# A change to a kernel

A Trainium2 kernel in Tile. Each change is traced through the code before it is run; then its result is given, and at the end why.

## The inputs

From the reference program:

~~~python
kernel_name = 'mk_gnn_preln_d1_gnn_r8_4bba0d'
~~~

The reference program's inputs, by name, type and shape:

~~~text
x: float32 [12500, 128]
src: int32 [400000]
dst: int32 [400000]
edge_attr_20: float32 [400000, 20]
edge_weight: float32 [400000]
L0_gnn_W_in2f: float32 [128, 128]
L0_gnn_W_f1: float32 [128, 20]
L0_gnn_b_f1: float32 [128]
L0_gnn_W_f2: float32 [128, 128]
L0_gnn_b_f2: float32 [128]
L0_gnn_W_o1: float32 [128, 128]
L0_gnn_b_o1: float32 [128]
L0_gnn_W_o2: float32 [128, 128]
L0_gnn_b_o2: float32 [128]
~~~

## The kernel

This version passes the check below. Parts that the changes do not touch are left out, as marked.

~~~python
import math
from contextlib import ExitStack
import concourse.bass as bass
import concourse.tile as tile
from concourse import mybir
from concourse._compat import with_exitstack
from concourse.masks import make_identity
F32 = mybir.dt.float32
BF = mybir.dt.bfloat16
I32 = mybir.dt.int32
F16 = mybir.dt.float16
AF = mybir.ActivationFunctionType
# ... lines 13 to 15 left out
PSUM = bass.MemoryType.PSUM
P = 128
EPS = 1e-5
ALPHA, MU = 0.01, 2.5
ZS = MU * (1.0 - ALPHA) * math.sqrt(2.0)
GC = (1.0 - ALPHA) / ZS
LIN = ALPHA / GC
SUP = 8
GRP = 4
WIN = 42
PARTS = (59, 59, 59, 59, 48, 37, 27, 20, 16, 7)
SENT_LAST = 2
BUFS = 3
SIGMA = 5.8
ROW = P + 1
BIG = 2047.0
ZP = 128
# ... lines 33 to 53 left out
):
    nc = tc.nc
    N, D = x.shape
    R, E = f_t.shape
    NT = E // P
    assert D == P and E % P == 0
    NB = (N + P - 1) // P
# ... lines 61 to 63 left out
    def bin_rows(t, b, n):
        return t[b * P:(b + n) * P, :].rearrange("(b p) f -> p b f", p=P)
    sups = chunks(NT, SUP)
    NS = len(sups)
    PER = SUP // GRP
    NG = (NT + GRP - 1) // GRP
    eps_of, left = [], NS
    for n in PARTS:
        n = min(n, left)
        if n:
            eps_of.append((NS - left, n))
            left -= n
    if left:
        eps_of[-1] = (eps_of[-1][0], eps_of[-1][1] + left)
    EPOCHS = len(eps_of)
    CAP, ZMIN = [], []
    for a, n in eps_of:
        mean = n * SUP * P * P / N
# ... lines 82 to 84 left out
    assert all(c <= CAP[k % BUFS] for k, c in enumerate(CAP)) and (EPOCHS - 1) // BUFS < GRP
    Q = [c // P for c in CAP]
    ROWS = 2 * max(Q)
    SPAN = [ROWS // q for q in Q]
    assert all(NB * c < 1 << 24 and c < BIG - 1 for c in CAP)
    const = ctx.enter_context(tc.tile_pool(name="const", bufs=1))
    dram = ctx.enter_context(tc.tile_pool(name="dram", bufs=1, space=bass.MemoryType.DRAM))
    h_dram = dram.tile([N + P, 3 * D], BF, name="h_dram")
    rel_dram = dram.tile([1, E], BF, name="rel_dram")
    stores = [dram.tile([NB * CAP[k], ROW], F32, name=f"buf{k}") for k in range(min(BUFS, EPOCHS))]
# ... lines 95 to 132 stand in the diff
    lh = const.tile([P, 2, NC], F32, name="lh")
    EARLY = eps_of[-SENT_LAST][0]
# ... lines 135 to 141 stand in the diff
    w_sb = const.tile([P, NT], F32, name="w_sb")
    base_i = const.tile([1, NG], I32, name="base_i")
    agg = const.tile([P, NB * P], F32, name="agg")
    w_in = const.tile([P, P], F32, name="w_in")
    w_f1 = const.tile([P, P], F32, name="w_f1")
    w_f2 = const.tile([P, P], F32, name="w_f2")
    b2 = const.tile([P, 1], F32, name="b2")
    b1 = const.tile([P, 1], F32, name="b1")
    bz = const.tile([P, 1], F32, name="bz")
    mark = const.tile([P, GRP], F32, name="mark")
    w_o1 = const.tile([P, P], F32, name="w_o1")
    w_o2 = const.tile([P, P], F32, name="w_o2")
    bo2 = const.tile([P, P], F32, name="bo2")
    CB = 2
    zero = const.tile([ZP, CB * max(c - z for c, z in zip(CAP[:BUFS], ZMIN)) * ROW // ZP], F32, name="zero")
    cleans = [(b, n) for b, n in chunks(NB - 1, CB)] + [(NB - 1, 1)]
    def clear(k, c, engine):
        b, n = cleans[c]
        if b == NB - 1:
            m = CAP[k] * ROW // ZP
            rows = bufs[k][b * CAP[k]:(b + 1) * CAP[k], :].rearrange("(p s) r -> p (s r)", p=ZP)
            for o, w in chunks(m, zero.shape[1]):
                engine.dma_start(rows[:, o:o + w], zero[:, :w])
            return None
        m = (CAP[k] - ZMIN[k]) * ROW // ZP
        rows = bufs[k][b * CAP[k]:(b + n) * CAP[k], :].rearrange("(b c) r -> b c r", c=CAP[k])[:, ZMIN[k]:, :]
        return engine.dma_start(rows.rearrange("b (p s) r -> p b (s r)", p=ZP),
                                zero[:, :n * m].rearrange("p (b m) -> p b m", b=n))
    HEAD = 4
    BY = 50
    x_sb = agg.rearrange("p (b d) -> p b d", d=D)
    mv = const.tile([P, NB, 2], F32, name="mv")
    rstd = const.tile([P, NB], F32, name="rstd")
    down = const.tile([P, NB], F32, name="down")
    def stats(pool, b):
        st = pool.tile([P, 6], F32, name="st")
# ... lines 178 to 185 stand in the diff
            for j in range(n):
                nc.scalar.activation(xn[:, j], x_sb[:, b + j, :], AF.Identity, scale=rstd[:, b + j:b + j + 1],
                                     bias=down[:, b + j:b + j + 1])
        def turned():
            pt = kept[0] = psum("pt")
            for j in range(n):
                nc.tensor.transpose(pt[:, j, :], xn[:, j], ident)
        def cut():
            nc.scalar.activation(xt[:, :n], kept[0][:, :n], AF.Relu)
        def product():
            ph = kept[0] = psum("ph")
            for j in range(n):
                nc.tensor.matmul(ph[:, j, :], xt[:, j, :], w_in, start=True, stop=True)
        def first_part():
            nc.scalar.activation(hs[:, :n, 0, :], kept[0][:, :n], AF.Copy)
            nc.vector.tensor_sub(left[:, :n], kept[0][:, :n], hs[:, :n, 0, :])
        def other_parts():
            nc.scalar.activation(hs[:, :n, 1, :], left[:, :n], AF.Copy)
            nc.vector.tensor_sub(hs[:, :n, 2, :], left[:, :n], hs[:, :n, 1, :])
            nc.sync.dma_start(h_dram[b * P:(b + n) * P, :].rearrange("(b p) d -> p b d", p=P),
                              hs[:, :n].rearrange("p n k d -> p n (k d)"))
        kept = [None]
        return [normed, turned, cut, product, first_part, other_parts]
# ... lines 209 to 228 left out
    def bent(unit, po, ge, sm):
        w = width(unit)
        nc.vector.tensor_add(sm[:, :w], po[:, :w], ge[:, :w])
    def rest(unit, sm, py):
        b, n, rows = unit
        for j in range(n):
            nc.tensor.matmul(py[:rows, j, :], sm[:, j * P:j * P + rows], w_o2, start=True, stop=True)
    def stored(unit, py, xr, ys, queue):
        b, n, rows = unit
        nc.vector.tensor_add(ys[:rows, :n], py[:rows, :n], xr[:rows, :n, :])
        if rows == P:
            queue.dma_start(bin_rows(out, b, n), ys[:, :n])
        else:
            queue.dma_start(out[b * P:N, :], ys[:rows, 0])
    with tc.tile_pool(name="ld", bufs=4) as ld, \
            tc.tile_pool(name="edge", bufs=2) as edge, \
            tc.tile_pool(name="cnt", bufs=3) as cnt, \
            tc.tile_pool(name="msg", bufs=6) as msg, \
            tc.tile_pool(name="row", bufs=4) as rowp, \
            tc.tile_pool(name="ps2", bufs=2, space=PSUM) as ps2, \
            tc.tile_pool(name="ps1", bufs=1, space=PSUM) as ps1, \
            tc.manual_schedule(engines={ET.PE, ET.DVE, ET.Activation, ET.SP}):
        marks = ps1.tile([P, GRP * P], F32, name="irow_ps")
        irow_ps = marks[:, 0:P]
        NF = 4
# ... lines 254 to 260 stand in the diff
        def bank(name):
            return ps2.tile([P, GRP, P], F32, name="pg")
        def whole_bins(to, sf, si):
            nc.vector.tensor_copy(sf, si)
            nc.vector.tensor_scalar(to, sf, 1.0 / P, -(P - 1) / (2.0 * P), op0=ALU.mult, op1=ALU.add)
            nc.vector.tensor_scalar(to, to, ROUND, None, op0=ALU.add)
            nc.vector.tensor_scalar(to, to, -ROUND, None, op0=ALU.add)
        def head_of(c):
            a, n = c * CH, min(CH, NT - c * CH)
            s0, m = a // GRP, (n + GRP - 1) // GRP
            rw = rowp.tile([P, ROWS, ROW], F32, name="rw").rearrange("p q r -> p (q r)")
            di, si, rel = rw[:, 0:n].bitcast(I32), rw[:, CH:CH + n].bitcast(I32), rw[:, 2 * CH:2 * CH + n]
            sf = rw[:, 0:n]
            rb = parts_tile()[:, :, 0, :]
            z = 0 if c else FEW
            base_f = edge.tile([1, CH // GRP], F32, name="base_f")
            cells = [(j * P, min(P, n - j * P)) for j in range((n + P - 1) // P)]
            kept = [None]
            def fetched():
                nc.sync.dma_start(di, dst_col[:, a:a + n])
                nc.sync.dma_start(si, src_col[:, a:a + n])
            def based():
                nc.vector.tensor_copy(base_i[:, s0:s0 + m], di[0:1, 0:n:GRP])
                nc.vector.tensor_copy(base_f[:, :m], base_i[:, s0:s0 + m])
                if c == 0:
                    nc.vector.memset(base_f[:, :FEW // GRP], 0.0)
                nc.vector.tensor_copy(rel, di)
            def spread():
                pb = kept[0] = bank("pb")
# ... lines 290 to 292 left out
            def lowered():
                nc.vector.tensor_sub(rel, rel, kept[0].rearrange("p j e -> p (j e)")[:, :n])
            def turned():
                pd = kept[0] = bank("pd")
                for j, (o, w) in enumerate(cells):
                    nc.tensor.transpose(pd[:w, j, :], rel[:, o:o + w], ident)
            def written():
# ... lines 300 to 305 left out
                if w < P:
                    nc.scalar.activation(rb[:w, whole], kept[0][:w, whole], AF.Copy)
                    nc.sync.dma_start(rel_dram[0, (a + whole * P) * P:(a + n) * P].rearrange("(t e) -> t e", e=P),
# ... lines 309 to 312 left out
            def bounded():
                most = edge.tile([1, 1], F32, name="most")
                nc.vector.tensor_reduce(most, base_f[:, :early], op=ALU.max, axis=AX.X)
                nc.vector.tensor_scalar(bad[0:1, 2:3], most, float(HEAD * P - WIN), None, op0=ALU.is_gt)
                nc.vector.tensor_scalar(base_i[:, :early], base_f[:, :early], float(HEAD * P - WIN), None, op0=ALU.min)
            def binned():
                whole_bins(hi_f[:, a + z:a + n], sf[:, z:], si[:, z:])
            def placed():
                nc.vector.scalar_tensor_tensor(lo_b[:, a + z:a + n], hi_f[:, a + z:a + n], -float(P), sf[:, z:],
                                               op0=ALU.mult, op1=ALU.add)
            return dict(fetched=fetched, based=based, spread=spread, lowered=lowered, turned=turned, written=written,
                        limits=limits, bounded=bounded, binned=binned, placed=placed)
        one = head_of(0)
        ds = edge.tile([P, FEW], I32, name="ds", bufs=1)
        ss = edge.tile([P, FEW], I32, name="ss", bufs=1)
# ... lines 328 to 366 stand in the diff
            nc.sync.dma_start(bo2, b_o2.to_broadcast([P, P]))
        groups = [(t0 + a, g) for t0, nt in sups for a, g in chunks(nt, GRP)]
        flow, rest_of = [], list(range(EARLY, NS))
        start, gap = eps_of[1][0], (eps_of[5][0] - eps_of[1][0]) // (NS - EARLY)
        for s in range(EARLY):
            flow.append(s)
            if s >= start and (s - start) % gap == gap - 1 and rest_of:
                flow.append(rest_of.pop(0))
        flow += rest_of
        place_of = {s: i for i, s in enumerate(flow)}
        seq = [s * PER + i for s in flow for i in range(PER) if s * PER + i < NG]
# ... lines 378 to 381 left out
        epoch = [k for k, (a, n) in enumerate(eps_of) for _ in range(n)]
        first = {a * PER: k for k, (a, n) in enumerate(eps_of)}
        loaded, onehot, bins_of, slots, hidden, taken = {}, {}, {}, {}, {}, {}
        def load(s):
            if s >= NS:
                return
            t0, nt = sups[s]
            e0, n = t0 * P, nt * P
            fb = fbufs[place_of[s] % NF]
            if s > 0:
                nc.sync.dma_start(fb[0:R, :n], f_t[:, e0:e0 + n])
            loaded[s] = (fb,)
            if s > 2:
                targets(s)
        def targets(s):
            t0, nt = sups[s]
            e0, n = t0 * P, nt * P
            rb = ld.tile([P, SUP * P], BF, name="rbc", bufs=3)
            nc.sync.dma_start(rb[:, :n], rel_dram[:, e0:e0 + n].to_broadcast([P, n]))
            loaded[s] += (rb,)
            if s < FEW // SUP:
                loaded[s] += (h_first.rearrange("p b k d -> p (b k d)"),)
            else:
                window(s)
        def window(s):
            hw = ld.tile([P, PER, D], BF, name="hw")
            for i in range(PER):
                g = s * PER + i
                if g < NG:
# ... lines 411 to 434 stand in the diff
        def s_of(g):
            return g // PER
        def tiles_of(k):
            g = eps_of[k][0] * PER
            return sum(groups[i][1] for i in range(g, min(g + eps_of[k][1] * PER, NG)))
        def bins(g):
            if g >= NG:
                return
            t, n = groups[g]
            kept = s_of(g) >= EARLY
            so = cnt.tile([P, GRP, NB], F16, name="so_kept" if kept else "so", bufs=2 if kept else 3)
            if g in first:
                k = first[g]
                m = FEW if g == 0 else tiles_of(k)
                if s_of(g) < EARLY:
                    begins[k] = (t, cnt.tile([P, max(n for _, n in eps_of) * SUP], F32, name="hic", bufs=2))
                else:
                    begins[k] = (t, cnt.tile([P, eps_of[k][1] * SUP], F32, name=f"hic{k}", bufs=1))
                nc.vector.tensor_scalar(begins[k][1][:, :m], hi_f[:, t:t + m], float(CAP[k]), -BIG, op0=ALU.mult, op1=ALU.add)
                last[k] = none
            k = epoch[s_of(g)]
            before = last[k]
            for j in range(n):
                nc.vector.scalar_tensor_tensor(so[:, j], irow_ps[:, :NB], hi_f[:, t + j:t + j + 1],
                                               so[:, j - 1] if j else before, op0=ALU.is_equal, op1=ALU.add)
            last[k] = so[:, n - 1]
            bins_of[g] = (before, so)
        counts = {}
        def count(g):
            if g >= NG:
                return
            n = groups[g][1]
            before, so = bins_of.pop(g)
            pc = ps1.tile([P, GRP, P], F32, name="pc")[:, :, 0:NB]
            nc.tensor.matmul(pc[:, :n], tri, so[:, :n], start=True, stop=False, skip_group_check=True)
            if n > 1:
                nc.tensor.matmul(pc[:, 1:n], rest_h, so[:, :n - 1], start=False, stop=False, skip_group_check=True)
            nc.tensor.matmul(pc[:, 0], rest_h, before, start=False, stop=True, skip_group_check=True)
            counts[g] = pc
            if g + 1 == BY:
                pt = ps1.tile([P, GRP * P], F32, name="ph")[:, :NB]
                nc.tensor.matmul(pt, ones_h, so[:, n - 1], start=True, stop=True)
                mm = cnt.tile([P, 2], F32, name="mm")
                nc.vector.tensor_reduce(mm[:, 0:1], pt[:, :NB - 1], op=ALU.max, axis=AX.X)
                nc.vector.tensor_scalar(bad[:, 3:4], mm[:, 0:1], float(ZMIN[0]), None, op0=ALU.is_gt)
            if g + 1 in first or g + 1 == NG:
                k = epoch[g // PER]
                pt = ps1.tile([P, GRP, P], F32, name="ph")[:, 0, :NB]
                nc.tensor.matmul(pt, ones_h, so[:, n - 1], start=True, stop=True)
                mm = cnt.tile([P, 2], F32, name="mm")
                nc.vector.tensor_reduce(mm[:, 0:1], pt, op=ALU.max, axis=AX.X)
                nc.vector.tensor_reduce(mm[:, 1:2], pt[:, :NB - 1], op=ALU.min, axis=AX.X)
                i = 4 + 2 * k
                nc.vector.tensor_scalar(bad[:, i:i + 1], mm[:, 0:1], float(CAP[k]), None, op0=ALU.is_gt)
                nc.vector.tensor_scalar(bad[:, i + 1:i + 2], mm[:, 1:2], float(ZMIN[k]), None, op0=ALU.is_lt)
        def read(g):
            if g >= NG:
                return
            n = groups[g][1]
            sl = cnt.tile([P, GRP], F32, name="sl")
            pc = counts.pop(g)
            nc.vector.tensor_reduce(sl[:, :n], pc[:, :n], op=ALU.max, axis=AX.X)
            slots[g] = sl
        def number(g):
            if g >= NG:
                return
            (t, n), k = groups[g], epoch[g // PER]
            t0, hic = begins[k]
            if s_of(g) < EARLY:
                ix = cnt.tile([P, GRP], I32, name="ix", bufs=8)
            else:
                ix = ix_kept[:, t - kept_tile:t - kept_tile + n]
            nc.vector.scalar_tensor_tensor(ix[:, :n], slots.pop(g)[:, :n], BIG + CAP[k] - 1, hic[:, t - t0:t - t0 + n],
                                           op0=ALU.min, op1=ALU.add)
            taken[g] = ix
        units_of = {}
        def hide(g):
            if g >= NG:
                return
# ... lines 514 to 520 stand in the diff
                return
            n = groups[g][1] * P
            ge = edge.tile([P, GRP * P], F32, name="ge")
            nc.scalar.activation(ge[:, :n], units_of[g][:, :n], AF.Gelu, scale=ZS)
            hidden[g] = ge
        def smooth(g):
            if g >= NG:
                return
            n = groups[g][1] * P
            sm = edge.tile([P, GRP * P], F32, name="sm")
            nc.vector.scalar_tensor_tensor(sm[:, :n], units_of.pop(g)[:, :n], LIN, hidden[g][:, :n],
                                           op0=ALU.mult, op1=ALU.add)
            hidden[g] = sm
        rows_of = {}
        def gather(g):
            if g >= NG:
                return
            n = groups[g][1] * P
            o = g % PER * GRP * P
            oh, hw = onehot[g // PER], loaded[g // PER][2]
            ph = ps1.tile([P, GRP * P], F32, name="ph")
            if g // PER < FEW // SUP:
                for q in range(3):
                    nc.tensor.matmul(ph[:, :n], hw[:, q * D:(q + 1) * D], oh[:, o:o + n], start=(q == 0), stop=(q == 2))
            else:
                nc.tensor.matmul(ph[:, :n], hw[:3 * WIN, g % PER, :], oh[:3 * WIN, o:o + n], start=True, stop=True)
            rows_of[g] = ph
        def take(g):
            if g >= NG:
                return
            n = groups[g][1] * P
            hg = edge.tile([P, GRP * P], F32, name="hg")
            nc.scalar.activation(hg[:, :n], rows_of[g][:, :n], AF.Copy)
            rows_of[g] = hg
        pws = {}
        def weigh(g):
            if g >= NG:
                return
            n = groups[g][1] * P
            pw = ps1.tile([P, GRP * P], F32, name="pw")
            nc.tensor.matmul(pw[:, :n], w_f2, hidden.pop(g)[:, :n], start=True, stop=True)
            pws[g] = pw
        mixed = {}
        def mix(g):
            if g >= NG:
                return
            n = groups[g][1] * P
            mt = edge.tile([P, GRP * P], F32, name="mt")
            nc.vector.scalar_tensor_tensor(mt[:, :n], pws.pop(g)[:, :n], b2, rows_of.pop(g)[:, :n],
                                           op0=ALU.add, op1=ALU.mult)
            mixed[g] = mt
        def turn(g):
            n = groups[g][1]
            pt = ps1.tile([P, GRP, P], F32, name="pt")
            mt = mixed.pop(g)
            for j in range(n):
                if s_of(g) < EARLY:
                    nc.tensor.transpose(pt[:, j, :], mt[:, j * P:(j + 1) * P], ident)
                else:
                    nc.tensor.matmul(pt[:, j, :], mt[:, j * P:(j + 1) * P], w_o1, start=True, stop=True)
            mixed[g] = pt
        def send(g):
            t, n = groups[g]
            ms = msg.tile([P, GRP, ROW], F32, name="ms")
            m = epoch[s_of(g)] // BUFS
            if m:
                nc.scalar.activation(ms[:, :n, P], lo_b[:, t:t + n], AF.Identity, bias=mark[:, m:m + 1])
            else:
                nc.scalar.activation(ms[:, :n, P], lo_b[:, t:t + n], AF.Copy)
            pt = mixed.pop(g)
            for j in range(n):
                nc.scalar.activation(ms[:, j, 0:P], pt[:, j], AF.Copy, scale=w_sb[:, t + j:t + j + 1])
            if s_of(g) >= EARLY:
                nc.scalar.dma_start(kept_rows[:, t - kept_tile:t - kept_tile + n, :], ms[:, :n, :])
# ... lines 595 to 603 stand in the diff
                apart(i, f"slots{k}", f"slots{k}")
                if g < BY:
                    apart(i, "cleared", "filled")
        def apart(i, others, own):
            tc.declare_no_dep(i.ins, group=others, reason="slots are disjoint")
            tc.add_to_no_dep_group(own, i.ins)
        rows_in, sel, pgs = {}, {}, {}
        order_of = []
        for k in range(EPOCHS):
# ... lines 613 to 617 left out
        def fetch(k, c):
# ... lines 619 to 622 left out
            rw = rowp.tile([P, ROWS, ROW], F32, name="rw")
            nc.sync.dma_start(rw[:, :n * Q[k]].rearrange("p (b q) r -> p b (q r)", b=n),
                              bufs[k][b * CAP[k]:(b + n) * CAP[k], :].rearrange("(b p q) r -> p b (q r)", b=n, p=P))
# ... lines 626 to 638 left out
        def add(k, b, q):
# ... lines 640 to 668 left out
        def fold():
            dst = plain.pop(0)
            w = dst.shape[1]
            po = ps1.tile([P, GRP * P], F32, name=("pu", "ph")[len(folded) % 2])
            nc.tensor.matmul(po[:, :w], w_o1, dst, start=True, stop=True)
            nc.scalar.activation(dst, po[:, :w], AF.Copy)
            folded.append(w)
        folded = []
        AHEAD = 4
        def begin(k):
            for c in order_of[k][:AHEAD]:
                fetch(k, c)
        def parts(k, upto):
            nonlocal done
            while done < upto:
                add(k, *work[done])
# ... lines 685 to 773 stand in the diff
            pb1 = bank("pb1")[:, 0, :]
            nc.tensor.matmul(pb1, lift, w_o2, start=True, stop=True)
            nc.vector.tensor_add(bo2, bo2, pb1)
        def named(make, names):
            box = {}
            def run(name, begin):
                if begin:
                    box.update(make())
                box[name]()
            return [lambda name=name, i=i: run(name, i == 0) for i, name in enumerate(names)]
        def old_piece(a, n):
            for b, m in chunks(n, n if a + n < NB else n - 1):
                if a + b < NB - 1:
                    nc.sync.dma_start(x_sb[:, a + b:a + b + m, :], bin_rows(x, a + b, m))
                else:
                    nc.sync.dma_start(x_sb[:LASTB, NB - 1, :], x[(NB - 1) * P:N, :])
        def rows_unit(b, n):
            rw = rowp.tile([P, ROWS, ROW], F32, name="rw")
            four = [rw[:, j * GRP:(j + 1) * GRP, 0:P] for j in range(3)]
            return dict(enumerate(rows_of_h(b, n, *four, parts_tile(), bank)))
        PIECE = 12
        loads = [lambda a=a, n=n: old_piece(HEAD + a, n) for a, n in chunks(NB - HEAD, PIECE)]
        single = [lambda b=b: stats(edge, b) for b in range(HEAD, NB)]
        steps = [one["placed"], loads.pop(0), one["limits"]]
        heads_of = [named(lambda c=c: head_of(c),
                          ("fetched", "based", "spread", "lowered", "turned", "written", "binned", "placed", "limits"))
                    for c in range(1, NC)]
        steps.append(heads_of[0].pop(0))
        for c in range(1, NC):
            if loads:
                steps.append(loads.pop(0))
            if c + 1 < NC:
                steps.append(heads_of[c].pop(0))
            for f in heads_of[c - 1]:
                steps.append(f)
                if c > 1:
                    steps.append(single.pop(0))
        steps += loads + [late_loads, later_loads, last_loads]
        for i in range(0, len(single), 2):
            steps.append(lambda two=single[i:i + 2]: [f() for f in two])
        steps.append(lambda: deviations(HEAD, NB))
        units_of_rows = [named(lambda b=b, n=n: rows_unit(HEAD + b, n), range(6)) for b, n in chunks(NB - HEAD, GRP)]
        for i in range(0, len(units_of_rows), 2):
            for pair in zip(*units_of_rows[i:i + 2]):
                steps += pair
        steps.append(output_bias)
# ... lines 820 to 831 stand in the diff
        def chores(g):
            nonlocal cleared, at_first, work, done, lo, hi
            k = epoch[g // PER]
            g0, ng = eps_of[k][0] * PER, min(eps_of[k][1] * PER, NG - eps_of[k][0] * PER)
            i = g - g0
            if i == 0:
                cleared = 0
            if g < BY:
                while at_first < min(len(cleans) - 1, -(-(g - 5) * (len(cleans) - 1) // (BY - 12))):
                    apart(clear(0, at_first, nc.sync), "filled", "cleared")
                    at_first += 1
            elif k + 1 < BUFS:
                past = BY if k == 0 else 0
                upto = min(len(cleans), -(-(i + 1 - past) * len(cleans) // (ng - 4 - past)))
                while cleared < upto:
                    clear(k + 1, cleared, nc.sync)
                    cleared += 1
            if k and i == 0:
                while plain:
# ... lines 851 to 898 left out
        def homes():
# ... lines 900 to 906 left out
            for name in ("hg", "mt", "hg", "mt"):
                yield edge.tile([P, GRP * P], F32, name=name)
# ... lines 909 to 922 left out
                back[g] = msg.tile([P, GRP, ROW], F32, name="ms")
# ... lines 924 to 946 left out
        def first_half():
            unit = ready.pop(0)
            ge = edge.tile([P, GRP * P], F32, name="ge")
            nc.scalar.activation(ge[:, :width(unit)], part_of(unit), AF.Gelu, scale=ZS / LIN, bias=bz)
            opened.append((unit, ge))
        def between():
            unit, ge = opened.pop(0)
            sm = edge.tile([P, GRP * P], F32, name="sm")
            nc.gpsimd.tensor_add(sm[:, :width(unit)], part_of(unit), ge[:, :width(unit)])
            smoothed.append((unit, sm))
        def second_half():
            unit, sm = smoothed.pop(0)
            py = ps1.tile([P, GRP, P], F32, name=other(0, ("pu", "ph", "pw", "pt")))
# ... lines 960 to 965 left out
            stored(unit, py, xr, msg.tile([P, GRP, ROW], F32, name="ms")[:, :, 0:P], nc.sync)
# ... lines 967 to 992 left out
    with tc.tile_pool(name="fps", bufs=1, space=PSUM) as fps:
# ... lines 994 to 999 left out
        nc.vector.tensor_reduce(bs, bad, op=ALU.add, axis=AX.X)
        pn = fps.tile([P, 1], F32, name="pn")
        nc.tensor.matmul(pn, onesb, bs, start=True, stop=True)
# ... lines 1003 to 1005 left out
    with tc.If(flag > 0):
        with tc.tile_pool(name="gl", bufs=1) as gl, tc.tile_pool(name="gps", bufs=1, space=PSUM) as gps:
# ... lines 1008 to 1015 left out
            before = gl.tile([P, P], F32, name="before")
# ... lines 1017 to 1019 left out
            with tc.For_i(0, NT, 1) as t:
# ... lines 1021 to 1031 left out
                hg = gl.tile([P, D], F32, name="ghg")
# ... lines 1033 to 1046 left out
                pu = gps.tile([P, P], F32, name="gpu")
                nc.tensor.matmul(pu, w_f1[:R + 1, :], fb, start=True, stop=True)
                ge = gl.tile([P, P], F32, name="gge")
                nc.scalar.activation(ge, pu, AF.Gelu, scale=ZS)
                sm = gl.tile([P, P], F32, name="gsm")
                nc.vector.scalar_tensor_tensor(sm, pu, LIN, ge, op0=ALU.mult, op1=ALU.add)
                pw = gps.tile([P, P], F32, name="gpw")
                nc.tensor.matmul(pw, ones1[:, :P], b2row, start=True, stop=False)
                nc.tensor.matmul(pw, sm, w_f2, start=False, stop=True)
                ms = gl.tile([P, P], F32, name="gms")
# ... lines 1057 to 1064 left out
                ix = gl.tile([P, 1], I32, name="gix")
# ... lines 1066 to 1069 left out
            for b, n in chunks(NB, GRP):
                pt = gps.tile([P, GRP * P], F32, name="gpt")
# ... lines 1072 to 1078 left out
        with tc.tile_pool(name="gfin", bufs=1) as fin, tc.tile_pool(name="gfps", bufs=1, space=PSUM) as fps:
            for unit in units:
                xr, ys = fin.tile([P, GRP, P], F32, name="xr"), fin.tile([P, GRP, P], F32, name="ys")
                ge, sm = fin.tile([P, GRP * P], F32, name="fge"), fin.tile([P, GRP * P], F32, name="fsm")
# ... lines 1083 to 1126 left out
~~~

## The check

Each version is built for the chip and then run in the instruction-level simulator with its race detector on. The run must end, and the outputs must be finite and agree with the reference within bounds. A version can fail by a data race, a semaphore race, a deadlock, NaN or inf, wrong values, a read of memory that it has not written, or a refusal by the build. The simulator fills memory that was never written with NaN and refuses most reads of bytes that still belong to an earlier tile. Tile gives a tile its slot at its first write; tiles of one tag take their slots in the order in which the code first writes them, while other ready work may be reordered; a deadlock over slots is found when the kernel is built. The race detector takes semaphore waits and drains, with what follows from them, as order. Queue order serves between TensorE's matmuls and transposes, except in the row-tile case below; on another engine it does not order a compute instruction's write after an earlier compute instruction's read, whatever the distance. It also counts as data races, when nothing orders them, two engines on one PSUM bank and 32-partition quadrant, reads included; two matmuls from different row tiles of one tiling mode into one bank and quadrant; and two Pool instructions in which different Q7 cores both read or both write the same 16 partitions, the cores being counted from each operand's start partition. A wait on an engine's compute instruction covers its earlier compute instructions. Most reads of SBUF or PSUM bytes last written under another tensor's name are refused, padding included.

## Change 1, to the kernel above

~~~diff
--- before.py
+++ after.py
@@ -95,38 +95,40 @@
     bufs = [stores[k % BUFS][0:NB * CAP[k], :] for k in range(EPOCHS)]
     tab = dram.tile([N + P, D], F32, name="tab")
     ident = const.tile([P, P], F32, name="ident")
-    make_identity(nc, ident)
-    eps = const.tile([P, 1], F32, name="eps")
-    nc.vector.memset(eps, EPS)
     ones1 = const.tile([1, P], F32, name="ones1")
-    nc.vector.memset(ones1, 1.0)
     pcol = const.tile([P, 1], F32, name="pcol")
     nc.gpsimd.iota(pcol, pattern=[[0, 1]], base=0, channel_multiplier=1,
                    allow_small_or_imprecise_dtypes=True)
     prow = const.tile([P, 1], F32, name="prow")
-    nc.vector.tensor_scalar(prow, pcol, float(WIN), -float(WIN), op0=ALU.is_ge, op1=ALU.mult)
-    nc.vector.tensor_add(prow, prow, pcol)
     late = const.tile([P, 1], F32, name="late")
-    nc.vector.tensor_scalar(late, pcol, float(2 * WIN), -float(WIN), op0=ALU.is_ge, op1=ALU.mult)
-    nc.vector.tensor_add(prow, prow, late)
     nrow = const.tile([P, 1], F32, name="nrow")
-    nc.vector.tensor_scalar(nrow, prow, -1.0, None, op0=ALU.mult)
+    pneg = const.tile([P, 1], F32, name="pneg")
+    def rows_in_thirds():
+        nc.vector.tensor_scalar(prow, pcol, float(WIN), -float(WIN), op0=ALU.is_ge, op1=ALU.mult)
+        nc.vector.tensor_add(prow, prow, pcol)
+        nc.vector.tensor_scalar(late, pcol, float(2 * WIN), -float(WIN), op0=ALU.is_ge, op1=ALU.mult)
+        nc.vector.tensor_add(prow, prow, late)
+        nc.vector.tensor_scalar(nrow, prow, -1.0, None, op0=ALU.mult)
     irow = const.tile([P, P], F32, name="irow")
     nc.gpsimd.iota(irow, pattern=[[1, P]], base=0, channel_multiplier=0,
                    allow_small_or_imprecise_dtypes=True)
+    make_identity(nc, ident)
     tri = const.tile([P, P], F16, name="tri")
     lift = const.tile([P, P], F32, name="lift")
     ones_h = const.tile([P, P], F16, name="ones_h")
     rest_h = const.tile([P, P], F16, name="rest_h")
     none = const.tile([P, NB], F16, name="none")
-    def counting_constants():
+    def early_constants():
+        nc.vector.memset(onesb, 1.0)
+        nc.vector.memset(ones_h, 1.0)
+        nc.vector.memset(none, 0.0)
         nc.vector.tensor_scalar(lift, ident, BIG, None, op0=ALU.mult)
         nc.vector.scalar_tensor_tensor(tri, irow, pcol, lift, op0=ALU.is_gt, op1=ALU.add)
-        nc.vector.memset(ones_h, 1.0)
         nc.vector.tensor_sub(rest_h, ones_h, tri)
-        nc.vector.memset(none, 0.0)
+        nc.vector.tensor_scalar(pneg, pcol, -1.0, None, op0=ALU.mult)
+        nc.vector.memset(ones1, 1.0)
+        nc.vector.memset(bad, 0.0)
     onesb = const.tile([P, P], F32, name="onesb")
-    nc.vector.memset(onesb, 1.0)
     CH = 4 * P
     NC = (NT + CH - 1) // CH
     bad = const.tile([P, 4 + 2 * EPOCHS], F32, name="bad")
@@ -135,7 +137,6 @@
     kept_tile = EARLY * SUP
     ix_kept = const.tile([P, NT - kept_tile], I32, name="ix_kept")
     kept_rows = dram.tile([P, NT - kept_tile, ROW], F32, name="kept_rows")
-    nc.vector.memset(bad, 0.0)
     hi_f = const.tile([P, NT], F32, name="hi_f")
     lo_w = const.tile([P, NT + NT % 2], BF, name="lo_b")
     lo_b = lo_w[:, 0:NT]
@@ -178,8 +179,7 @@
         nc.vector.bn_stats(st, x_sb[:, b, :])
         nc.vector.bn_aggr(mv[:, b, :], st)
     def deviations(a, b):
-        nc.scalar.activation(rstd[:, a:b], mv[:, a:b, 1], AF.Sqrt, bias=eps)
-        nc.vector.reciprocal(rstd[:, a:b], rstd[:, a:b])
+        nc.gpsimd.tensor_scalar(rstd[:, a:b], mv[:, a:b, 1], EPS, -0.5, op0=ALU.add, op1=ALU.pow)
         nc.vector.scalar_tensor_tensor(down[:, a:b], mv[:, a:b, 0], -1.0, rstd[:, a:b], op0=ALU.mult, op1=ALU.mult)
     def rows_of_h(b, n, xn, xt, left, hs, psum):
         def normed():
@@ -254,7 +254,7 @@
         fbufs = [ld.tile([P, SUP * P], F32, name=f"f{i}", bufs=1) for i in range(NF)]
         def fill(i, engine):
             engine.memset(fbufs[i], 1.0)
-        FEW = 6 * SUP
+        FEW = 10 * SUP
         def parts_tile():
             return edge.tile([P, GRP, 3, D], BF, name="hs")
         early = (eps_of[0][1] + 3) * PER
@@ -328,39 +328,36 @@
         dsf = edge.tile([P, FEW], F32, name="dsf", bufs=1)
         ssf = edge.tile([P, FEW], F32, name="ssf", bufs=1)
         h_first = const.tile([P, 1, 3, D], BF, name="h_first")
-        nc.sync.dma_start(ds, dst_col[:, 0:FEW])
         nc.scalar.dma_start(x_sb[:, 0:1, :], bin_rows(x, 0, 1))
         nc.sync.dma_start(ss, src_col[:, 0:FEW])
         nc.scalar.dma_start(w_in, w_in_t)
+        nc.sync.dma_start(ds, dst_col[:, 0:FEW])
         fill(0, nc.vector)
-        fill(1, nc.vector)
-        nc.vector.tensor_copy(irow_ps, irow)
-        nc.gpsimd.memset(w_f1, 0.0)
+        early_constants()
+        nc.sync.dma_start(fbufs[0][0:R, :], f_t[:, 0:SUP * P])
         nc.sync.dma_start(w_f1[0:R, :], w_f1_t)
         nc.sync.dma_start(w_f1[R:R + 1, :], b_f1)
-        nc.sync.dma_start(fbufs[0][0:R, :], f_t[:, 0:SUP * P])
-        nc.scalar.dma_start(x_sb[:, 1:HEAD, :], bin_rows(x, 1, HEAD - 1))
-        nc.scalar.dma_start(w_o1, w_o1_t)
         nc.sync.dma_start(w_f2, w_f2_t)
         nc.sync.dma_start(b2, b_f2.rearrange("o p -> p o"))
-        nc.sync.dma_start(w_sb[:, 0:CH], w_col[:, 0:CH])
-        one["fetched"]()
-        zr = edge.tile([P, 3 * D], BF, name="zr", bufs=1)
-        def quiet_ends():
-            for t in (zero, fbufs[2], zr, fbufs[3], x_sb[:, NB - 1, :]):
-                nc.vector.memset(t[:, 0:2], 0.0)
-            nc.gpsimd.memset(zero, 0.0)
-            clear(0, len(cleans) - 1, nc.gpsimd)
-            fill(2, nc.gpsimd)
-            nc.gpsimd.memset(zr, 0.0)
-            nc.gpsimd.dma_start(h_dram[NB * P:N + P, :], zr[:N + P - NB * P, :])
-            fill(3, nc.gpsimd)
-            nc.gpsimd.memset(x_sb[:, NB - 1, :], 0.0)
+        nc.sync.dma_start(w_sb[:, 0:FEW], w_col[:, 0:FEW])
         spare = const.tile([P, 2], F32, name="spare")
-        nc.scalar.activation(spare[:, 0:1], eps, AF.Sqrt)
+        nc.scalar.activation(spare[:, 0:1], onesb[:, 0:1], AF.Gelu)
+        nc.scalar.activation(irow_ps, irow, AF.Copy)
+        nc.gpsimd.memset(zero, 0.0)
+        clear(0, len(cleans) - 1, nc.gpsimd)
+        nc.gpsimd.dma_start(h_dram[NB * P:N + P, :], zero[:N + P - NB * P, 0:3 * D // 2].bitcast(BF))
+        nc.gpsimd.memset(x_sb[:, NB - 1, :], 0.0)
+        def more_loads():
+            for i in range(1, NF):
+                nc.sync.dma_start(fbufs[i][R:R + 1, :], fbufs[0][R:R + 1, :])
+            nc.sync.dma_start(x_sb[:, 1:HEAD, :], bin_rows(x, 1, HEAD - 1))
+            load(1)
+            one["fetched"]()
+            nc.sync.dma_start(w_sb[:, FEW:CH], w_col[:, FEW:CH])
         def late_loads():
             nc.sync.dma_start(w_sb[:, CH:NT], w_col[:, CH:NT])
         def later_loads():
+            nc.sync.dma_start(w_o1, w_o1_t)
             nc.sync.dma_start(w_o2, w_o2_t)
             nc.sync.dma_start(b1, b_o1.rearrange("o p -> p o"))
         def last_loads():
@@ -411,24 +408,15 @@
                     at = nc.sync.value_load(base_i[0:1, g:g + 1], min_val=0, max_val=N)
                     nc.sync.dma_start(hw[:3 * WIN, i, :], h_dram[bass.ds(at, WIN), :].rearrange("r (k d) -> k r d", k=3))
             loaded[s] += (hw,)
-        def pick(s):
-            n = sups[s][1] * P
-            oh = edge.tile([P, SUP * P], BF, name="oh", bufs=3)
-            nc.vector.tensor_scalar(oh[:, :n], loaded[s][1][:, :n], pcol, None, op0=ALU.is_equal)
-            onehot[s] = oh
         def pick_part(g):
             if g >= NG:
                 return
             s, i = divmod(g, PER)
-            if s < FEW // SUP:
-                if i == 0:
-                    pick(s)
-                return
             if i == 0:
                 onehot[s] = edge.tile([P, SUP * P], BF, name="oh", bufs=3)
             o, n = i * GRP * P, groups[g][1] * P
             oh = onehot[s][:, o:o + n]
-            nc.scalar.activation(oh, loaded[s][1][:, o:o + n], AF.Abs, bias=nrow)
+            nc.scalar.activation(oh, loaded[s][1][:, o:o + n], AF.Abs, bias=pneg if s < FEW // SUP else nrow)
             nc.scalar.activation(oh, oh, AF.Relu, scale=-1.0, bias=onesb[:, 0:1])
         last = {}
         begins = {}
@@ -514,7 +502,7 @@
             n = groups[g][1] * P
             o = g % PER * GRP * P
             pu = ps1.tile([P, GRP * P], F32, name="pu")
-            nc.tensor.matmul(pu[:, :n], w_f1, loaded[g // PER][0][:, o:o + n], start=True, stop=True)
+            nc.tensor.matmul(pu[:, :n], w_f1[:R + 1], loaded[g // PER][0][:R + 1, o:o + n], start=True, stop=True)
             units_of[g] = pu
         def bend(g):
             if g >= NG:
@@ -595,9 +583,11 @@
                 return
             scatter(g, ms)
         def scatter(g, ms):
-            t, n = groups[g]
-            k, ix = epoch[g // PER], taken.pop(g)
-            for j in range(n):
+            ix = taken.pop(g)
+            for j in range(groups[g][1]):
+                scatter_tile(g, ms, ix, j)
+        def scatter_tile(g, ms, ix, j):
+                k = epoch[g // PER]
                 i = nc.gpsimd.indirect_dma_start(
                     out=bufs[k][:, :], out_offset=bass.IndirectOffsetOnAxis(ap=ix[:, j:j + 1], axis=0),
                     in_=ms[:, j, :], in_offset=None)
@@ -685,89 +675,131 @@
                 done += 1
         WAIT = 4
         LEFT = 36
-        def few_bins():
-            whole_bins(hi_f[:, 0:FEW], ssf, ss)
+        def few_places():
             nc.vector.scalar_tensor_tensor(lo_b[:, 0:FEW], hi_f[:, 0:FEW], -float(P), ssf, op0=ALU.mult, op1=ALU.add)
         def other_starts():
             m = tiles_of(0)
             nc.vector.tensor_scalar(begins[0][1][:, FEW:m], hi_f[:, FEW:m], float(CAP[0]), -BIG, op0=ALU.mult, op1=ALU.add)
-        def spread_group(g):
-            pb = bank("pb")
-            for j in range(GRP):
+        def spread_tiles(g, pb, a, n):
+            for j in range(a, a + n):
                 t = g * GRP + j
                 nc.tensor.transpose(pb[:, j, :], dsf[:, t:t + 1].to_broadcast([P, P]), ident)
-            return pb.rearrange("p j e -> p (j e)")
         def pick_group(g, pb):
-            nc.vector.tensor_scalar(onehot[0][:, g * GRP * P:(g + 1) * GRP * P], pb, pcol, None, op0=ALU.is_equal)
+            nc.vector.tensor_scalar(onehot[0][:, g * GRP * P:(g + 1) * GRP * P], pb.rearrange("p j e -> p (j e)"), pcol,
+                                    None, op0=ALU.is_equal)
         def single_bank(name):
             return ps1.tile([P, GRP, P], F32, name=name)
-        nc.vector.tensor_copy(dsf, ds)
-        pb0 = spread_group(0)
-        pd = ps1.tile([P, GRP * P], F32, name="pw")
-        nc.tensor.transpose(pd[:FEW, 0:P], dsf, ident)
+        onehot[0] = edge.tile([P, SUP * P], BF, name="oh", bufs=3)
+        loaded[0] = (fbufs[0], None, h_first.rearrange("p b k d -> p (b k d)"))
+        pu, pw, ph, pt = [ps1.tile([P, GRP * P], F32, name=name) for name in ("pu", "pw", "ph", "pt")]
+        ge, sm, hg, mt = [edge.tile([P, GRP * P], F32, name=name) for name in ("ge", "sm", "hg", "mt")]
+        ms = msg.tile([P, GRP, ROW], F32, name="ms")
+        few = edge.tile([FEW, P], BF, name="few", bufs=1)
+        pb0 = bank("pb")
+        rw = rowp.tile([P, ROWS, ROW], F32, name="rw")
+        normed, turned, shorn, product, first_part, other_parts = rows_of_h(
+            0, 1, *[rw[:, j * GRP:(j + 1) * GRP, 0:P] for j in range(3)], h_first,
+            lambda name: {"pt": pt, "ph": ph}[name].rearrange("p (j e) -> p j e", j=GRP))
+        def idle(n):
+            for _ in range(n):
+                nc.tensor.matmul(pt[:, 0:P], onesb, onesb, start=True, stop=True)
+        def hide_cut(o, w):
+            nc.tensor.matmul(pu[:, o:o + w], w_f1[:R + 1], fbufs[0][:R + 1, o:o + w], start=True, stop=True)
+        def bend_cut(o, w):
+            nc.scalar.activation(ge[:, o:o + w], pu[:, o:o + w], AF.Gelu, scale=ZS)
+        def smooth_cut(o, w):
+            nc.vector.scalar_tensor_tensor(sm[:, o:o + w], pu[:, o:o + w], LIN, ge[:, o:o + w], op0=ALU.mult, op1=ALU.add)
+        def gather_cut(o, w):
+            for q in range(3):
+                nc.tensor.matmul(ph[:, o:o + w], h_first[:, 0, q, :], onehot[0][:, o:o + w], start=(q == 0), stop=(q == 2))
+        def take_cut(o, w):
+            nc.scalar.activation(hg[:, o:o + w], ph[:, o:o + w], AF.Copy)
+        def weigh_cut(o, w):
+            nc.tensor.matmul(pw[:, o:o + w], w_f2, sm[:, o:o + w], start=True, stop=True)
+        def mix_cut(o, w):
+            nc.vector.scalar_tensor_tensor(mt[:, o:o + w], pw[:, o:o + w], b2, hg[:, o:o + w], op0=ALU.add, op1=ALU.mult)
+        def turn_tile(j):
+            nc.tensor.transpose(pt[:, j * P:(j + 1) * P], mt[:, j * P:(j + 1) * P], ident)
+        def send_tile(j, ix):
+            nc.scalar.activation(ms[:, j, 0:P], pt[:, j * P:(j + 1) * P], AF.Copy, scale=w_sb[:, j:j + 1])
+            scatter_tile(0, ms, ix, j)
+        one_cut, others = (0, P), (P, (GRP - 1) * P)
+        idle(8)
         stats(edge, 0)
         deviations(0, 1)
-        few = edge.tile([FEW, P], BF, name="few", bufs=1)
-        nc.scalar.activation(few, pd[:FEW, 0:P], AF.Copy)
+        nc.vector.tensor_copy(dsf, ds)
+        normed()
+        nc.tensor.transpose(pw[:FEW, 0:P], dsf, ident)
+        spread_tiles(0, pb0, 0, 2)
+        turned()
+        nc.scalar.activation(few, pw[:FEW, 0:P], AF.Copy)
         nc.sync.dma_start(rel_dram[0, 0:FEW * P].rearrange("(t e) -> t e", e=P), few)
-        few_bins()
-        rw = rowp.tile([P, ROWS, ROW], F32, name="rw")
-        normed, turned, shorn, product, first_part, other_parts = rows_of_h(
-            0, 1, *[rw[:, j * GRP:(j + 1) * GRP, 0:P] for j in range(3)], h_first, single_bank)
-        normed()
-        turned()
-        onehot[0] = edge.tile([P, SUP * P], BF, name="oh", bufs=3)
+        more_loads()
+        whole_bins(hi_f[:, 0:FEW], ssf, ss)
+        bins(0)
+        shorn()
+        hide_cut(*one_cut)
+        product()
+        spread_tiles(0, pb0, 2, 2)
+        bend_cut(*one_cut)
+        first_part()
         pick_group(0, pb0)
-        shorn()
-        loaded[0] = (fbufs[0], None, h_first.rearrange("p b k d -> p (b k d)"))
-        hide(0)
-        nc.vector.tensor_scalar(w_f2, w_f2, GC, None, op0=ALU.mult)
-        nc.vector.tensor_scalar(w_o1, w_o1, LIN, None, op0=ALU.mult)
-        for b in range(1, HEAD):
-            stats(edge, b)
-        deviations(1, HEAD)
-        nc.scalar.activation(spare[:, 1:2], eps, AF.Gelu)
-        product()
-        counting_constants()
-        bins(0)
-        quiet_ends()
-        load(1)
-        first_part()
-        bend(0)
+        nc.scalar.activation(w_f2, w_f2, AF.Copy, scale=GC)
         other_parts()
-        smooth(0)
-        pb1 = spread_group(1)
         count(0)
+        gather_cut(*one_cut)
+        smooth_cut(*one_cut)
+        take_cut(*one_cut)
+        weigh_cut(*one_cut)
+        hide_cut(*others)
         read(0)
-        gather(0)
         number(0)
-        take(0)
-        weigh(0)
-        mix(0)
+        ix0 = taken.pop(0)
+        few_places()
+        mix_cut(*one_cut)
+        nc.scalar.activation(ms[:, :, P], lo_b[:, 0:GRP], AF.Copy)
+        bend_cut(*others)
+        gather_cut(*others)
+        turn_tile(0)
+        send_tile(0, ix0)
+        smooth_cut(*others)
+        weigh_cut(*others)
+        take_cut(*others)
         targets(1)
         load(2)
         targets(2)
-        turn(0)
-        send(0)
+        pb1 = bank("pb")
+        spread_tiles(1, pb1, 0, GRP)
+        mix_cut(*others)
+        bins(1)
+        for j in range(1, GRP):
+            turn_tile(j)
+            send_tile(j, ix0)
         hide(1)
+        count(1)
         bend(1)
         pick_group(1, pb1)
-        bins(1)
-        count(1)
         smooth(1)
         read(1)
-        pick(1)
+        pick_part(PER)
         bins(2)
+        pick_part(PER + 1)
         rw = rowp.tile([P, ROWS, ROW], F32, name="rw")
         heads = rows_of_h(1, HEAD - 1, *[rw[:, j * GRP:(j + 1) * GRP, 0:P] for j in range(3)], parts_tile(), bank)
-        opening = [one["based"], heads[0], one["spread"], heads[1], one["lowered"], heads[2], one["turned"], heads[3],
-                   one["written"], heads[4], one["bounded"], heads[5], one["binned"], other_starts]
+        def head_stats():
+            for b in range(2, HEAD):
+                stats(edge, b)
+        opening = [lambda: stats(edge, 1), head_stats, lambda: deviations(1, HEAD), one["based"], heads[0], one["spread"],
+                   heads[1], one["lowered"], heads[2], one["turned"], heads[3], one["written"], heads[4], one["bounded"],
+                   heads[5], one["binned"], other_starts, rows_in_thirds]
+        apart_by = 0
         cleared = at_first = done = 0
         work = []
         def output_bias():
             for m in range(1, GRP):
                 nc.vector.tensor_scalar(marks[:, m * P:(m + 1) * P], irow, float(m * P), None, op0=ALU.add)
                 nc.vector.memset(mark[:, m:m + 1], float(m * P))
+            nc.vector.tensor_scalar(w_o1, w_o1, LIN, None, op0=ALU.mult)
             nc.vector.tensor_scalar(w_o2, w_o2, GC, None, op0=ALU.mult)
             nc.vector.tensor_scalar(bz, b1, ZS, None, op0=ALU.mult)
             nc.vector.tensor_scalar(lift, onesb, b1, LIN, op0=ALU.mult, op1=ALU.mult)
@@ -820,12 +852,14 @@
         COUNT = len(steps)
         taken_steps = slot = 0
         def step():
-            nonlocal taken_steps, slot
+            nonlocal taken_steps, slot, apart_by
             if opening:
-                opening.pop(0)()
+                apart_by += 1
+                if apart_by % 2 == 0:
+                    opening.pop(0)()
                 return
             slot += 1
-            while taken_steps < COUNT and taken_steps * 3 * (eps_of[0][1] * PER - 15) < slot * COUNT:
+            while taken_steps < COUNT and taken_steps * 3 * (eps_of[0][1] * PER - 22) < slot * COUNT:
                 steps[taken_steps]()
                 taken_steps += 1
         lo = hi = 0
~~~

### Trace

1. The diff, in order.
- Constants: `eps` goes, `pneg` comes, `make_identity` moves after `irow`, and `rows_in_thirds` and `early_constants` become functions.
- `bad` memset moves into `early_constants`.
- `deviations`: Sqrt and reciprocal become a Pool `tensor_scalar` with add and pow.
- `FEW` goes from 48 to 80 tiles (`ds`, `ss`, `dsf`, `ssf`, `few`).
- Loads: `fbufs[1..3]` get only row R by DMA, `w_f1` loses its memset, `zr` is replaced by `zero`, `w_o1` loads later, and ACT writes `irow_ps`.
- `pick_part` uses ACT for all supers, with bias `pneg` below super 10.
- `hide` contracts R+1 rows.
- `scatter` is split into `scatter_tile`.
- Group 0 runs in two cuts (0,128) and (128,384), over tags pu, pw, ph, pt, ge, sm, hg, mt, ms.
- `opening` has 18 entries taken every second step; the pace constant goes from 15 to 22; `w_o1` is scaled in `output_bias`.

2. Python names. `early_constants` uses `onesb` and `bad`, both created below its definition but before its call after `fill(0, nc.vector)`. `apart_by = 0` is bound in the enclosing function before `step` declares it nonlocal. `scatter_tile` has `g`, `k`, `ix`, `j` for the scatter and the later `apart` lines. No printed line still names `eps`; the omitted ones cannot be judged.

3. Constants in DVE order: `onesb`, `ones_h`, `none`, `lift` (from `ident`, Pool), `tri`, `rest_h`, `pneg`, `ones1`, `bad`. First readers: `idle(8)` reads `onesb`, the Gelu on `spare` reads `onesb[:, 0:1]`, `bins(0)` reads `none`, `count(0)` reads `tri` and `rest_h`. All are written before them in code.

4. Does `hide` read unwritten rows? `fbufs[0]` is memset whole by DVE, then rows 0:R are loaded. `more_loads` copies row R into `fbufs[1]`, `[2]`, `[3]` before `load(1)`. `load(s)` writes rows 0:R. The matmul takes `w_f1[:R + 1]` and `[:R + 1, o:o + n]`. `w_f1` has rows 0:R from `w_f1_t` and row R from `b_f1`; the fallback also takes `w_f1[:R + 1, :]`. Rows above R are not touched by a printed reader. The shorter contraction starts at partition 0, and both cuts use the same row tile, so no second row tile of the same mode enters pu's bank. Closed.

5. `zero[:N + P - NB * P, 0:3 * D // 2].bitcast(BF)`: 192 fp32 columns are 384 bf16, matching `3 * D` columns of `h_dram`. `zero` is memset whole by Pool in the line before the clear and is never written later in the printed code. Its width, CB times (CAP−ZMIN) times 129/128, needs only 192; the value of ZMIN is left out, but slots per bin run to hundreds.

6. The Pool `deviations`. Operands are `mv[:, a:b, 1]` and `rstd`, both SBUF, so the Trainium skill's rule that GpSimd cannot touch PSUM is met. (var+EPS)^−0.5 equals the old value. Columns: `stats(0)` precedes `deviations(0,1)`; entry 0 does block 1, `head_stats` blocks 2 and 3, then `deviations(1,4)`; the steps do blocks 4 to NB−1. The last block's unloaded rows are memset on Pool before `old_piece` loads it. Variance 0 gives about 316, finite. DVE reading Pool's result is a tracked dependency on tile `rstd`.

7. PSUM in group 0. pt: `idle` writes 0:128, `turned` overwrites it, `shorn` reads it, then `turn_tile(0)` writes and `send_tile(0)` reads. For j=1..3 PE writes other columns of that bank while ACT has read the earlier ones; one tile, one bank, and the tracker serializes different engines there. ph: `product` writes 0:128, `first_part` reads, `gather_cut(0,128)` runs three matmuls with start on q=0, then the cut at 128 starts again. As the Trainium skill says of PSUM, the second start clears bits over the bank, not data, and the first group is already finished. pu: the second `hide_cut` comes after `bend_cut` and `smooth_cut` of the first. pw: the `few` transpose is read by ACT before `weigh_cut` writes. Bank total: pg two, plus irow_ps, pc, ph, pu, pw, pt, eight in all.

8. Slots. rw: `normed` writes first, `one` at `fetched` next, the heads' rw third; four buffers. oh: three, two used before the loop. so: bins(0), bins(1), bins(2) fill three; count(0), count(1) precede the loop. pc: read(0) precedes count(1). pg: pb0's last read is `pick_group(0, pb0)`, pb1 is the second. ms: `ms[:, :, P]` is the tag's first write. Code order on every manual queue agrees with the dependencies, so no cycle appears.

9. Group 0 data: `whole_bins` writes `hi_f[:, 0:80]` before `bins(0)`, whose `m` is FEW=80. `few_places` writes `lo_b` before ACT copies four columns into `ms`. `w_sb[:, 0:80]` is loaded early, 80:512 in `more_loads`. w_f2 is scaled by GC on ACT before `weigh_cut`. Each scattered row has all 129 columns. `ix0` is held before the loop.

10. Does the slower opening let a window read too early? The pace formula gives 3·(118−22)=288 slots, or three steps a group, as 3·(118−15) did. The 18 entries need 36 steps, 12 groups; formerly 14 entries took about 5. That is exactly the change of 7 in the constant. The first window is now super 10, group 20. `based` runs at step 8, `written` at 24, `bounded` at 28, `heads[5]` at 30, `other_starts` at 34, `rows_in_thirds` at 36, `one["placed"]` at 37. With a lead of three supers, as `load(s)` after a prologue of 1 and 2 suggests, load(10) falls near group 14, about step 42. The loop line itself is left out, but the old margin (window 6 near group 6, opening done near 5) is kept.

11. FEW=80 values. Chunk 0's `based` zeroes 20 base entries, so `written` stores the same raw dst values that `few` stored; targets 1 to 9 read equal bytes either way. `pick_part` gives relu(1−|rel−p|), exact in bf16 for small integers. Would the first 10240 edges lie under node 128? The existing head limit has 496 tiles within 512 rows, which implies a strongly front-heavy dst; at 80 tiles this is plausible though not shown. A violation is meant to raise `bad`, whose `limits` lines are left out.

12. `w_o1`: loaded in `later_loads`, scaled in `output_bias`, both in the steps, finished near step 324, about group 108. Its printed readers are `turn` for kept supers, which enter `flow` after super 59 (group 118), and `fold` later. Ordered.

13. Weighing: no certain fault follows. The riskiest new access is the window and `nrow` reads for super 10 against the half-rate opening; the 36-step budget of step 10 closes it. Residual doubt sits in the omitted loop and in the data bound for FEW. The forecast is a pass.

Verdict before the run: it passes the check (chance of passing: 77 in 100).

### Result

The version was refused by the build.

~~~text
AssertionError: tensor_scalar on nc.gpsimd: op0=add and op1=pow must each be one of bypass, add, subtract, mult, max, min, is_equal, is_gt, is_ge, is_le, is_lt, the Pool engine's TENSOR_SCALAR op set (neuron-cc: NCC_IXCG966 "Instruction engine check failed (Pool)"; a bit-vector op pair is a Vector-engine-only form there, NCC_IBIR766). not_equal and the bit-vector ops run on nc.vector.tensor_scalar; divide, pow, mod and abs_max on neither engine's tensor_scalar
  line 1158, in kernel: gnn_kernel(tc, *args)
  line 729, in gnn_kernel: deviations(0, 1)
  line 182, in deviations: nc.gpsimd.tensor_scalar(rstd[:, a:b], mv[:, a:b, 1], EPS, -0.5, op0=ALU.add, op1=ALU.pow)
~~~

## Trying a fix

The message refuses `op0=add and op1=pow` on `nc.gpsimd`: the Pool engine's TENSOR_SCALAR set has no pow, and neither engine's `tensor_scalar` takes it. The call is the new line in `deviations`, first reached by `deviations(0, 1)` at line 729. The trace's step 6 checked memory, values and dependencies of this line, but not its operations. Moving it to DVE would therefore fail too. The repair tried here supplies (variance + EPS)^-0.5 without pow, and, to keep the change's removal of the Sqrt activation, without ACT. The fp32 bit pattern, read as an integer, multiplied by -0.5 and added to 1597463007, gives a first guess within about 3.5 percent; three Newton steps bring it to fp32 rounding. `down` serves as scratch before its own write. No other printed line uses pow, and all calls share this function.

~~~diff
--- before.py
+++ after.py
@@ -180,5 +180,13 @@
         nc.vector.bn_aggr(mv[:, b, :], st)
     def deviations(a, b):
-        nc.gpsimd.tensor_scalar(rstd[:, a:b], mv[:, a:b, 1], EPS, -0.5, op0=ALU.add, op1=ALU.pow)
+        y, w, v = rstd[:, a:b], down[:, a:b], mv[:, a:b, 1]
+        nc.vector.tensor_scalar(y, v, EPS, None, op0=ALU.add)
+        nc.vector.tensor_scalar(v, v, EPS, -0.5, op0=ALU.add, op1=ALU.mult)
+        nc.vector.tensor_copy(w, y.bitcast(I32))
+        nc.vector.tensor_scalar(y.bitcast(I32), w, -0.5, 1597463007.0, op0=ALU.mult, op1=ALU.add)
+        for _ in range(3):
+            nc.vector.tensor_mul(w, y, y)
+            nc.vector.tensor_mul(w, w, v)
+            nc.vector.scalar_tensor_tensor(y, w, 1.5, y, op0=ALU.add, op1=ALU.mult)
         nc.vector.scalar_tensor_tensor(down[:, a:b], mv[:, a:b, 0], -1.0, rstd[:, a:b], op0=ALU.mult, op1=ALU.mult)
     def rows_of_h(b, n, xn, xt, left, hs, psum):
~~~

Only add, mult and copy remain, with the int32 read and write that `tensor_copy(rel, di)` and the `base_i` lines already use. The error falls from 3.5e-2 through about 2e-3 and 5e-6 to rounding, and variance 0 stays finite. No tile is added, and DVE order agrees with the data flow. `mv[:, a:b, 1]` is overwritten, which a left-out reader could notice. The larger risk is a second fault of this wide change, hidden because the build stopped early: slots, space or the wider `FEW`. Chance of passing: 69 in 100.

The patched version passed the check.

The run confirms that the build now accepts `deviations` and that the outputs agree with the reference; the patched version was not run on a chip. The patch cures the fault and keeps the Sqrt activation out. It gives up the root's place on Pool: 13 Vector instructions per call replace one Pool instruction. The guess's accuracy was not measured separately, and no other printed place needs mending.

## Why change 1 failed

The rule that decides the case comes from the message alone: an engine's `tensor_scalar` takes only the ops in that engine's set, and on `nc.gpsimd` the builder tests both ops as it creates the instruction. Legal operands and right algebra do not help. Before the change these lines were protected because the root was a Sqrt activation on ScalarE with `bias=eps`, followed by `nc.vector.reciprocal`.

On a chip. The build refuses this version, so no program exists and nothing reaches a chip.

The trace in hindsight. Step 6 went wrong. It tested the memory ("both SBUF"), the formula, the column ranges and the DVE dependency, and assumed that an expression with the right value is also an instruction that the engine has.

The printed code carried a warning. The other printed `tensor_scalar` calls use `mult`, `add`, `is_ge`, `is_gt`, `is_lt`, `is_equal` and `min`; `ALU.pow` stands only in the new line. The other printed direct Pool compute calls are `memset`, `iota` and `tensor_add`. Both the use of `tensor_scalar` on Pool and the op were new. The code alone raises the suspicion, and knowledge of the builder's rule settles it.

Step 13 therefore ranked the riskiest new access wrongly: it chose the window reads of super 10, a scheduling question, above an instruction built in the prologue, and its forecast of a pass was wrong. The step counts in step 10 (18 entries, 36 steps) recount correctly, but the group at which `load(10)` falls was a supposition. The patched version keeps the opening's half rate and the wider `FEW`, and it passed, so these doubts of step 13 led to no failure in the check.

To carry over. When a change moves arithmetic to another engine or gives an instruction an ALU op that no other line uses in that engine's form of it, check that the engine's instruction accepts that op, besides checking operand memory and the algebra.
